# Pairing the head-strip gathers and rebalancing the SBUF buffers of the attention stack and the FFN tail

A Trainium2 kernel in Tile, reviewed for correctness before it was run.

## The reference

~~~python
import numpy as np
import jax
import jax.numpy as jnp
def _softmax(x, axis=-1):
    return jax.nn.softmax(x, axis=axis)
def _gelu(x):
    return jax.nn.gelu(x, approximate=True)
def _silu(x):
    return jax.nn.silu(x)
def _sigmoid(x):
    return jax.nn.sigmoid(x)
def _layernorm(x, axis=-1, eps=1e-05):
    m = jnp.mean(x, axis=axis, keepdims=True)
    v = jnp.var(x, axis=axis, keepdims=True)
    return (x - m) / jnp.sqrt(v + eps)
def _scatter_add(tgt, idx, src, axis=0):
    return tgt.at[idx].add(src)
def _segment_sum(src, seg, n):
    return jax.ops.segment_sum(src, seg, n)
kernel_name = 'mk_seq_preln_d1_jaxref_r8_0c1830'
def setup_inputs(seed: int=0):
    np.random.seed(seed)
    _w = jnp.asarray
    def _L0_attn_setup():
        import jax, jax.numpy as jnp
        import numpy as np
        D, B, L, E, H, F = (6, 4, 256, 128, 16, 512)
        DH = E // H
        DECAY = 16.0
        CSCALE = 1.0
        EPS = 1e-05
        def _ln(x, w, b):
            m = jnp.mean(x, axis=-1, keepdims=True)
            v = jnp.mean(jnp.square(x - m), axis=-1, keepdims=True)
            return (x - m) * jax.lax.rsqrt(v + EPS) * w + b
        key = jax.random.key(seed)
        ks = jax.random.split(key, 10)
        s = 0.02
        f32 = jnp.float32
        return {'x': jax.random.normal(ks[0], (B, L, E), f32), 'Wq': jax.random.normal(ks[1], (D, E, E), f32) * s, 'Wk': jax.random.normal(ks[2], (D, E, E), f32) * s, 'bq': jnp.zeros((D, E), f32), 'bk': jnp.zeros((D, E), f32), 'ln1_w': jnp.ones((D, E), f32), 'ln1_b': jnp.zeros((D, E), f32), 'ln2_w': jnp.ones((D, E), f32), 'ln2_b': jnp.zeros((D, E), f32), 'ln3_w': jnp.ones((D, E), f32), 'ln3_b': jnp.zeros((D, E), f32), 'W1': jax.random.normal(ks[3], (D, F, E), f32) * s, 'b1': jnp.zeros((D, F), f32), 'W2': jax.random.normal(ks[4], (D, E, F), f32) * s, 'b2': jnp.zeros((D, E), f32)}
    _L0_attn_in = _L0_attn_setup()
    def _L0_ffn_setup():
        import jax, jax.numpy as jnp
        import numpy as np
        D_IN, D_HID = (128, 512)
        def _ternary(key, shape):
            return jax.random.randint(key, shape, -1, 2).astype(jnp.float32)
        def _tlin(x, w, s):
            return jnp.einsum('bsi,oi->bso', x, w) * s
        key = jax.random.key(seed)
        ks = jax.random.split(key, 12)
        inv = lambda fan: 1.0 / np.sqrt(fan).astype(np.float32)
        return {'x': jax.random.normal(ks[0], (4, 256, D_IN), dtype=jnp.float32), 'w1_w': _ternary(ks[1], (D_HID, D_IN)), 'w1_s': jax.random.uniform(ks[2], (D_HID,), dtype=jnp.float32) * inv(D_IN), 'w2_w': _ternary(ks[3], (D_HID, D_IN)), 'w2_s': jax.random.uniform(ks[4], (D_HID,), dtype=jnp.float32) * inv(D_IN), 'h1_w': _ternary(ks[5], (D_HID, D_HID)), 'h1_s': jax.random.uniform(ks[6], (D_HID,), dtype=jnp.float32) * inv(D_HID), 'h2_w': _ternary(ks[7], (D_HID, D_HID)), 'h2_s': jax.random.uniform(ks[8], (D_HID,), dtype=jnp.float32) * inv(D_HID), 'w3_w': _ternary(ks[9], (D_IN, D_HID)), 'w3_s': jax.random.uniform(ks[10], (D_IN,), dtype=jnp.float32) * inv(D_HID)}
    _L0_ffn_in = _L0_ffn_setup()
    _d = {'L0_attn_x': _L0_attn_in['x'], 'L0_attn_Wq': _L0_attn_in['Wq'], 'L0_attn_Wk': _L0_attn_in['Wk'], 'L0_attn_bq': _L0_attn_in['bq'], 'L0_attn_bk': _L0_attn_in['bk'], 'L0_attn_ln1_w': _L0_attn_in['ln1_w'], 'L0_attn_ln1_b': _L0_attn_in['ln1_b'], 'L0_attn_ln2_w': _L0_attn_in['ln2_w'], 'L0_attn_ln2_b': _L0_attn_in['ln2_b'], 'L0_attn_ln3_w': _L0_attn_in['ln3_w'], 'L0_attn_ln3_b': _L0_attn_in['ln3_b'], 'L0_attn_W1': _L0_attn_in['W1'], 'L0_attn_b1': _L0_attn_in['b1'], 'L0_attn_W2': _L0_attn_in['W2'], 'L0_attn_b2': _L0_attn_in['b2'], 'L0_ffn_w1_w': _L0_ffn_in['w1_w'], 'L0_ffn_w1_s': _L0_ffn_in['w1_s'], 'L0_ffn_w2_w': _L0_ffn_in['w2_w'], 'L0_ffn_w2_s': _L0_ffn_in['w2_s'], 'L0_ffn_h1_w': _L0_ffn_in['h1_w'], 'L0_ffn_h1_s': _L0_ffn_in['h1_s'], 'L0_ffn_h2_w': _L0_ffn_in['h2_w'], 'L0_ffn_h2_s': _L0_ffn_in['h2_s'], 'L0_ffn_w3_w': _L0_ffn_in['w3_w'], 'L0_ffn_w3_s': _L0_ffn_in['w3_s']}
    _x0 = _d['L0_attn_x']
    _d['L0_attn_x'] = jax.random.normal(jax.random.fold_in(jax.random.key(seed), 1), (8, 512, 128), dtype=_x0.dtype)
    del _x0
    return _d
def reference(L0_attn_x, L0_attn_Wq, L0_attn_Wk, L0_attn_bq, L0_attn_bk, L0_attn_ln1_w, L0_attn_ln1_b, L0_attn_ln2_w, L0_attn_ln2_b, L0_attn_ln3_w, L0_attn_ln3_b, L0_attn_W1, L0_attn_b1, L0_attn_W2, L0_attn_b2, L0_ffn_w1_w, L0_ffn_w1_s, L0_ffn_w2_w, L0_ffn_w2_s, L0_ffn_h1_w, L0_ffn_h1_s, L0_ffn_h2_w, L0_ffn_h2_s, L0_ffn_w3_w, L0_ffn_w3_s):
    def _L0_attn_ref(x, Wq, Wk, bq, bk, ln1_w, ln1_b, ln2_w, ln2_b, ln3_w, ln3_b, W1, b1, W2, b2):
        import jax, jax.numpy as jnp
        import numpy as np
        D, B, L, E, H, F = (6, 4, 256, 128, 16, 512)
        DH = E // H
        DECAY = 16.0
        CSCALE = 1.0
        EPS = 1e-05
        def _ln(x, w, b):
            m = jnp.mean(x, axis=-1, keepdims=True)
            v = jnp.mean(jnp.square(x - m), axis=-1, keepdims=True)
            return (x - m) * jax.lax.rsqrt(v + EPS) * w + b
        seq = x.shape[1]
        pos = jnp.arange(seq)
        rel = jnp.exp(-jnp.abs(pos[:, None] - pos[None, :]).astype(x.dtype) / DECAY)
        inv_sqrt_d = 1.0 / np.sqrt(DH)
        def layer(h, p):
            wq, wk, bq_, bk_, l1w, l1b, l2w, l2b, l3w, l3b, w1, b1_, w2, b2_ = p
            bh, sl, _ = h.shape
            q = (h @ wq.T + bq_).reshape(bh, sl, H, DH)
            k = (h @ wk.T + bk_).reshape(bh, sl, H, DH)
            scores = jnp.einsum('blhd,bmhd->bhlm', q, k) * inv_sqrt_d
            w_avg = jax.nn.softmax(scores, axis=-1).mean(axis=1)
            new_w = jax.nn.softmax(CSCALE * w_avg + rel[None], axis=-1)
            sa = jnp.einsum('blm,bme->ble', new_w, h)
            h1 = _ln(h + sa, l1w, l1b)
            h2 = _ln(h1, l2w, l2b)
            ff = jax.nn.relu(h2 @ w1.T + b1_) @ w2.T + b2_
            return (_ln(h2 + ff, l3w, l3b), None)
        out, _ = jax.lax.scan(layer, x, (Wq, Wk, bq, bk, ln1_w, ln1_b, ln2_w, ln2_b, ln3_w, ln3_b, W1, b1, W2, b2))
        return out
    def _L0_ffn_ref(x, w1_w, w1_s, w2_w, w2_s, h1_w, h1_s, h2_w, h2_s, w3_w, w3_s):
        import jax, jax.numpy as jnp
        import numpy as np
        D_IN, D_HID = (128, 512)
        def _ternary(key, shape):
            return jax.random.randint(key, shape, -1, 2).astype(jnp.float32)
        def _tlin(x, w, s):
            return jnp.einsum('bsi,oi->bso', x, w) * s
        h = jax.nn.silu(_tlin(x, w1_w, w1_s)) * _tlin(x, w2_w, w2_s)
        h = jax.nn.gelu(_tlin(h, h1_w, h1_s), approximate=False)
        h = jax.nn.gelu(_tlin(h, h2_w, h2_s), approximate=False)
        return _tlin(h, w3_w, w3_s)
    x = L0_attn_x
    x = x + _L0_attn_ref(_layernorm(x, axis=-1), L0_attn_Wq, L0_attn_Wk, L0_attn_bq, L0_attn_bk, L0_attn_ln1_w, L0_attn_ln1_b, L0_attn_ln2_w, L0_attn_ln2_b, L0_attn_ln3_w, L0_attn_ln3_b, L0_attn_W1, L0_attn_b1, L0_attn_W2, L0_attn_b2)
    x = x + _L0_ffn_ref(_layernorm(x, axis=-1), L0_ffn_w1_w, L0_ffn_w1_s, L0_ffn_w2_w, L0_ffn_w2_s, L0_ffn_h1_w, L0_ffn_h1_s, L0_ffn_h2_w, L0_ffn_h2_s, L0_ffn_w3_w, L0_ffn_w3_s)
    return x
_drawn_inputs = setup_inputs
def setup_inputs(seed=0):
    import zlib
    import numpy as np
    out = dict(_drawn_inputs(seed))
    spreads = {'L0_attn_bq': (0.0, 0.1),
     'L0_attn_bk': (0.0, 0.1),
     'L0_attn_ln1_w': (1.0, 0.2),
     'L0_attn_ln1_b': (0.0, 0.1),
     'L0_attn_ln2_w': (1.0, 0.2),
     'L0_attn_ln2_b': (0.0, 0.1),
     'L0_attn_ln3_w': (1.0, 0.2),
     'L0_attn_ln3_b': (0.0, 0.1),
     'L0_attn_b1': (0.0, 0.1),
     'L0_attn_b2': (0.0, 0.1)}
    factors = {}
    for name, (base, spread) in spreads.items():
        noise = np.random.default_rng([zlib.crc32(name.encode()), seed]).standard_normal(out[name].shape)
        drawn = base * np.exp(spread * noise) if base else spread * noise
        out[name] = jnp.asarray(drawn.astype(out[name].dtype))
    for name, factor in factors.items():
        out[name] = (out[name] * factor).astype(out[name].dtype)
    return out
~~~

## The kernel before

This version passed the check below.

~~~python
import math
from contextlib import ExitStack
import concourse.bass as bass
import concourse.tile as tile
from concourse import mybir
from concourse.masks import make_identity
from concourse._compat import with_exitstack
F32 = mybir.dt.float32
F32R = mybir.dt.float32r
I32 = mybir.dt.int32
AF = mybir.ActivationFunctionType
ALU = mybir.AluOpType
AX = mybir.AxisListType
PSUM = bass.MemoryType.PSUM
P = 128
H = 16
STRIPS = 4
PER_STRIP = H // STRIPS
QB = 32
DECAY = 16.0
EPS = 1e-5
LOW12 = -(1 << 12)
ROWS = ["ln1_w", "ln1_b", "ln2_w", "ln2_b", "ln3_w", "ln3_b", "b2"]
@with_exitstack
def attn_stack_then_ffn(ctx: ExitStack, tc: tile.TileContext, a: dict, out: bass.AP):
    nc = tc.nc
    ctx.enter_context(tc.manual_schedule())
    x = a["x"]
    B, L, E = x.shape
    D = a["bq_col"].shape[1]
    F = a["w1t"].shape[2]
    HID = a["f_w1t"].shape[1]
    assert E == P and L == 512
    LC = L // P
    FC = F // P
    HC = HID // P
    NB = P // QB
    ISD = 1.0 / math.sqrt(E // H)
    EW = E + 4
    const = ctx.enter_context(tc.tile_pool(name="const", bufs=1))
    wts = ctx.enter_context(tc.tile_pool(name="wts", bufs=1))
    state = ctx.enter_context(tc.tile_pool(name="state", bufs=1))
    proj = ctx.enter_context(tc.tile_pool(name="proj", bufs=2))
    epool = ctx.enter_context(tc.tile_pool(name="e", bufs=4))
    work = ctx.enter_context(tc.tile_pool(name="work", bufs=2))
    small = ctx.enter_context(tc.tile_pool(name="small", bufs=6))
    ps_big = ctx.enter_context(tc.tile_pool(name="ps_big", bufs=6, space=PSUM))
    ps_fix = ctx.enter_context(tc.tile_pool(name="ps_fix", bufs=1, space=PSUM))
    ps_one = ctx.enter_context(tc.tile_pool(name="ps_one", bufs=1, space=PSUM))
    ident = const.tile([P, P], F32, name="ident")
    make_identity(nc, ident)
    one_head = const.tile([P, PER_STRIP], F32, name="one_head")
    nc.vector.tensor_reduce(
        one_head, ident.rearrange("p (i j d) -> p j i d", i=STRIPS, j=PER_STRIP), AX.XY, ALU.add
    )
    mask = const.tile([P, PER_STRIP, QB], F32, name="mask")
    nc.vector.tensor_copy(mask, one_head.unsqueeze(2).to_broadcast([P, PER_STRIP, QB]))
    pick = const.tile([P, QB], F32, name="pick")
    nc.vector.tensor_reduce(
        pick, ident.rearrange("p (j l) -> p l j", j=PER_STRIP), AX.X, ALU.add
    )
    neg_half = const.tile([P, LC], F32, name="neg_half")
    nc.vector.memset(neg_half, -0.5)
    eps = const.tile([P, LC], F32, name="eps")
    nc.vector.memset(eps, EPS)
    decay = const.tile([P, 2 * LC - 1, P], F32, name="decay")
    nc.gpsimd.iota(
        decay, pattern=[[P, 2 * LC - 1], [-1, P]], base=-(LC - 1) * P, channel_multiplier=1,
        allow_small_or_imprecise_dtypes=True,
    )
    nc.scalar.activation(decay, decay, AF.Abs)
    nc.scalar.activation(decay, decay, AF.Exp, scale=-1.0 / DECAY)
    nc.scalar.activation(decay, decay, AF.Exp)
    hs = []
    for b in range(B):
        hs.append(state.tile([P, LC, EW], F32, tag=f"h{b}", name=f"h{b}"))
        nc.vector.memset(hs[b][:, :, E : E + 1], 1.0)
    x_in = {}
    def load_x(b, n):
        t = state.tile([P, LC, E], F32, tag="x", name=f"x_{n}", bufs=3)
        nc.sync.dma_start(t, x[b].rearrange("(c p) e -> p c e", p=P))
        return t
    for b in range(2):
        x_in[b] = load_x(b, f"in{b}")
    lay = {}
    def load_layer(d):
        qk = wts.tile([P, 2, E], F32, tag="wqk", name=f"wqk_{d}", bufs=2)
        nc.sync.dma_start(qk, a["wqk"][d].rearrange("t e o -> e t o"))
        w1 = wts.tile([P, F], F32, tag="w1", name=f"w1_{d}", bufs=2)
        nc.sync.dma_start(w1, a["w1t"][d])
        w2 = wts.tile([P, FC, E], F32, tag="w2", name=f"w2_{d}", bufs=2)
        nc.sync.dma_start(w2, a["w2t"][d].rearrange("(c p) e -> p c e", p=P))
        r = wts.tile([P, len(ROWS), E], F32, tag="rows", name=f"rows_{d}", bufs=2)
        nc.sync.dma_start(
            r.rearrange("p k e -> p (k e)"),
            a["rows"][d].rearrange("k e -> (k e)").partition_broadcast(P),
        )
        rows = {name: r[:, k, :] for k, name in enumerate(ROWS)}
        b2s = wts.tile([P, E], F32, tag="b2s", name=f"b2s_{d}", bufs=2)
        nc.gpsimd.tensor_tensor(b2s, rows["ln2_b"], rows["b2"], ALU.add)
        rows["b2s"] = b2s
        lay[d] = (qk, w1, w2, rows)
    cols = {}
    for name, shape in (
        ("bq_col", [P, D]), ("bk_col", [P, D]), ("b1_col", [P, D * FC]),
        ("ln2w_col", [P, D]), ("ln2b_col", [P, D]), ("f_w1s_col", [P, HC]),
        ("f_w2s_col", [P, HC]), ("f_h1s_col", [P, HC]), ("f_h2s_col", [P, HC]),
    ):
        cols[name] = wts.tile(shape, F32, tag=name, name=name)
        nc.scalar.dma_start(cols[name], a[name])
    load_layer(0)
    fw1 = wts.tile([P, HID], F32, name="fw1")
    fw2 = wts.tile([P, HID], F32, name="fw2")
    fh1 = wts.tile([P, HC, HID], F32, name="fh1")
    fh2 = wts.tile([P, HC, HID], F32, name="fh2")
    fw3 = wts.tile([P, HC, E], F32, name="fw3")
    fw3s = wts.tile([P, E], F32, name="fw3s")
    def load_ffn():
        nc.sync.dma_start(fw1, a["f_w1t"])
        nc.sync.dma_start(fw2, a["f_w2t"])
        nc.sync.dma_start(fh1, a["f_h1t"].rearrange("(c p) o -> p c o", p=P))
        nc.sync.dma_start(fh2, a["f_h2t"].rearrange("(c p) o -> p c o", p=P))
        nc.sync.dma_start(fw3, a["f_w3t"].rearrange("(c p) o -> p c o", p=P))
        nc.sync.dma_start(fw3s, a["f_w3s"].partition_broadcast(P))
    bqs = wts.tile([P, D], F32, name="bqs")
    nc.vector.tensor_scalar_mul(bqs, cols["bq_col"], ISD)
    acc = ps_fix.tile([P, L], F32, name="acc")
    def one(shape, n):
        return ps_one.tile(shape, F32, tag="one", name=n)
    def ring(shape, n):
        return ps_big.tile(shape, F32, tag="big", name=n)
    def row(t):
        return t.unsqueeze(1).to_broadcast([P, LC, E])
    class Norm:
        def __init__(self, src, dst, n):
            self.src, self.dst = src, dst
            self.st = small.tile([P, LC, 6], F32, tag="st", name=f"st_{n}")
            self.mv = small.tile([P, LC, 2], F32, tag="mv", name=f"mv_{n}")
            self.rs = small.tile([P, LC], F32, tag="rs", name=f"rs_{n}")
        def stats(self, lo, hi):
            for c in range(lo, hi):
                nc.vector.bn_stats(self.st[:, c, :], self.src[:, c, :])
        def aggregate(self):
            for c in range(LC):
                nc.vector.bn_aggr(self.mv[:, c, :], self.st[:, c, :])
            nc.gpsimd.tensor_tensor(self.rs, self.mv[:, :, 1], eps, ALU.add)
            nc.gpsimd.tensor_tensor(self.rs, self.rs, neg_half, ALU.pow)
        def centre(self):
            nc.gpsimd.tensor_tensor(
                self.dst, self.src, self.mv[:, :, 0:1].to_broadcast([P, LC, E]), ALU.subtract
            )
        def scale(self):
            nc.gpsimd.tensor_tensor(
                self.dst, self.dst, self.rs.unsqueeze(2).to_broadcast([P, LC, E]), ALU.mult
            )
    def transpose(pt, src):
        for c in range(LC):
            nc.tensor.transpose(pt[:, c * P : (c + 1) * P], src[:, c, :], ident)
    def transposed(src, n):
        pt = one([P, L], f"pt_{n}")
        transpose(pt, src)
        return pt
    units = [(d, b) for d in range(D) for b in range(B)]
    U = len(units)
    PAIRS = LC * STRIPS * 2
    class Unit:
        def __init__(self, u):
            self.u = u
            self.d, self.b = units[u]
            self.n = f"{self.d}_{self.b}"
            self.h = hs[self.b]
            self.stacks = {}
        def norm_in(self):
            self.ln = Norm(x_in.pop(self.b), self.h[:, :, 0:E], f"in{self.b}")
        def turn_h(self, pt):
            transpose(pt, self.h[:, :, 0:E])
            self.hT = work.tile([P, L], F32, tag="hT", name=f"hT_{self.n}")
            return lambda: nc.scalar.copy(self.hT, pt)
        def project_k(self):
            d = self.d
            pk = one([P, L], f"pk_{self.n}")
            self.kT = work.tile([P, L], F32, tag="kT", name=f"kT_{self.n}", bufs=1)
            nc.tensor.matmul(pk, lay[d][0][:, 1, :], self.hT, start=True, stop=True)
            return lambda: nc.scalar.activation(
                self.kT, pk, AF.Identity, bias=cols["bk_col"][:, d : d + 1]
            )
        def project_q(self):
            d = self.d
            pq = one([P, L], f"pq_{self.n}")
            self.qT = work.tile([P, L], F32, tag="qT", name=f"qT_{self.n}", bufs=1)
            nc.tensor.matmul(pq, lay[d][0][:, 0, :], self.hT, start=True, stop=True)
            return lambda: nc.scalar.activation(
                self.qT, pq, AF.Identity, bias=bqs[:, d : d + 1], scale=ISD
            )
        def split(self, t, w):
            hi = work.tile([P, L], F32, tag=f"hi{w}", name=f"hi{w}_{self.n}", bufs=1)
            lo = work.tile([P, L], F32, tag=f"lo{w}", name=f"lo{w}_{self.n}", bufs=1)
            nc.vector.tensor_scalar(hi.bitcast(I32), t.bitcast(I32), LOW12, None, ALU.bitwise_and)
            nc.gpsimd.tensor_tensor(lo, t, hi, ALU.subtract)
            return hi, lo
        def split_k(self):
            self.kparts = self.split(self.kT, "k")
        def split_q(self):
            self.qparts = self.split(self.qT, "q")
        def stack_k(self):
            self.ks = proj.tile([P, STRIPS, L], F32, tag="ks", name=f"ks_{self.n}")
            for c in range(4):
                for i in range(STRIPS):
                    nc.sync.dma_start(
                        self.ks[32 * c : 32 * c + 32, i, :],
                        self.kparts[c % 2][32 * i : 32 * i + 32, :],
                    )
        def mask_q(self, two, k, lc):
            key = two, k
            if lc == 2 * two:
                self.stacks[key] = work.tile(
                    [P, 2, NB, PER_STRIP, QB], F32, tag=f"m{k}", name=f"m{k}_{self.n}_{two}", bufs=1
                )
            m = self.stacks[key]
            part = self.qparts[k][:, lc * P : (lc + 1) * P].rearrange("p (n l) -> p n l", l=QB)
            nc.gpsimd.tensor_tensor(
                m[:, lc - 2 * two],
                part.unsqueeze(2).to_broadcast([P, NB, PER_STRIP, QB]),
                mask.unsqueeze(1).to_broadcast([P, NB, PER_STRIP, QB]),
                ALU.mult,
            )
        def stack_q(self, two, k):
            if k == 0:
                self.stacks[two] = proj.tile(
                    [P, STRIPS, 2, NB * P], F32, tag="qs", name=f"qs_{self.n}_{two}"
                )
            m = self.stacks.pop((two, k))
            for c in (2 * k, 2 * k + 1):
                for i in range(STRIPS):
                    nc.sync.dma_start(
                        self.stacks[two][32 * c : 32 * c + 32, i].rearrange("p a q -> p (a q)"),
                        m[32 * i : 32 * i + 32].rearrange("p a n j l -> p (a n j l)"),
                    )
        def norm_a(self):
            self.ln = Norm(self.z1, self.z1, f"a{self.n}")
        def affine_a(self, k):
            rows = lay[self.d][3]
            if k == 0:
                nc.gpsimd.tensor_tensor(self.z1, self.z1, row(rows["ln1_w"]), ALU.mult)
            else:
                nc.gpsimd.tensor_tensor(self.z1, self.z1, row(rows["ln1_b"]), ALU.add)
        def norm_b(self):
            self.v = work.tile([P, LC, E], F32, tag="u", name=f"u_{self.n}", bufs=1)
            self.ln = Norm(self.z1, self.v, f"b{self.n}")
        def affine_b(self, k):
            rows = lay[self.d][3]
            if k == 0:
                self.z3 = work.tile([P, LC, E], F32, tag="z3", name=f"z3_{self.n}")
                nc.gpsimd.tensor_tensor(self.z3, self.v, row(rows["ln2_w"]), ALU.mult)
            else:
                nc.gpsimd.tensor_tensor(self.z3, self.z3, row(rows["b2s"]), ALU.add)
        def turn_u(self, pt):
            transpose(pt, self.v)
            self.uT = work.tile([P, L], F32, tag="uT", name=f"uT_{self.n}", bufs=1)
            d = self.d
            return lambda: nc.scalar.activation(
                self.uT, pt, AF.Identity,
                bias=cols["ln2b_col"][:, d : d + 1], scale=cols["ln2w_col"][:, d : d + 1],
            )
        def hidden(self, f):
            w1 = lay[self.d][1]
            if f == 0:
                self.g = work.tile([P, FC, L], F32, tag="g", name=f"g_{self.n}", bufs=1)
            pf = one([P, L], f"pf_{self.n}_{f}")
            nc.tensor.matmul(pf, w1[:, f * P : (f + 1) * P], self.uT, start=True, stop=True)
            k = self.d * FC + f
            return lambda: nc.scalar.activation(
                self.g[:, f, :], pf, AF.Relu, bias=cols["b1_col"][:, k : k + 1]
            )
        def mlp_out(self, half):
            w2 = lay[self.d][2]
            self.py = one([P, 2, E], f"py_{self.n}_{half}")
            for k in range(2):
                c = 2 * half + k
                for f in range(FC):
                    nc.tensor.matmul(
                        self.py[:, k, :], self.g[:, f, c * P : (c + 1) * P], w2[:, f, :],
                        start=(f == 0), stop=(f == FC - 1),
                    )
        def mlp_add(self, half):
            part = self.z3[:, 2 * half : 2 * half + 2, :]
            nc.vector.tensor_tensor(part, self.py, part, ALU.add)
        def norm_c(self):
            self.ln = Norm(self.z3, self.z3, f"c{self.n}")
        def affine_c(self, k):
            rows = lay[self.d][3]
            if k == 0:
                nc.gpsimd.tensor_tensor(self.z3, self.z3, row(rows["ln3_w"]), ALU.mult)
            else:
                nc.gpsimd.tensor_tensor(self.h[:, :, 0:E], self.z3, row(rows["ln3_b"]), ALU.add)
    class Group:
        def __init__(self, unit, lc, turn):
            self.unit, self.lc, self.turn = unit, lc, turn
            self.n = f"{unit.n}_{lc}_{turn}"
            self.e = epool.tile([P, NB, L], F32, tag="e", name=f"e_{self.n}")
            self.zs = small.tile([P, NB], F32, tag="zs", name=f"zs_{self.n}")
        def scores(self, half):
            un, i = self.unit, self.turn
            qs = un.stacks[self.lc // 2][:, i, self.lc % 2, :]
            ps, top = [], []
            for s in range(2):
                nb = 2 * half + s
                ps.append(ring([P, L], f"ps_{self.n}_{nb}"))
                top.append(small.tile([P, 1], F32, tag="top", name=f"top_{self.n}_{nb}", bufs=12))
                nc.tensor.matmul(
                    ps[s],
                    qs[:, nb * P : (nb + 1) * P].bitcast(F32R),
                    un.ks[:, i, :].bitcast(F32R),
                    start=True, stop=True,
                )
            def peak():
                for s in range(2):
                    nc.vector.tensor_reduce(top[s], ps[s], AX.X, ALU.max, negate=True)
            def exps():
                for s in range(2):
                    nb = 2 * half + s
                    nc.scalar.activation(
                        self.e[:, nb, :], ps[s], AF.Exp, bias=top[s],
                        accum_out=self.zs[:, nb : nb + 1],
                    )
            return peak, exps
        def weights(self):
            r = small.tile([P, NB], F32, tag="r", name=f"r_{self.n}")
            nc.vector.reciprocal(r, self.zs)
            self.rp = small.tile([P, NB, QB], F32, tag="rp", name=f"rp_{self.n}", bufs=4)
            nc.gpsimd.tensor_tensor(
                self.rp,
                pick.unsqueeze(1).to_broadcast([P, NB, QB]),
                r.unsqueeze(2).to_broadcast([P, NB, QB]),
                ALU.mult,
            )
        def gather(self):
            for nb in range(NB):
                nc.tensor.matmul(
                    acc[nb * QB : (nb + 1) * QB, :], self.rp[:, nb, :], self.e[:, nb, :],
                    start=(self.turn == 0), stop=(self.turn == STRIPS - 1),
                )
        def mix_exp(self):
            self.w = work.tile([P, LC, P], F32, tag="w", name=f"w_{self.n}")
            nc.scalar.activation(
                self.w.rearrange("p c l -> p (c l)"), acc, AF.Exp, scale=1.0 / H
            )
        def mix_turn(self):
            self.pt = transposed(self.w, f"w{self.n}")
        def mix_decay(self):
            lc = self.lc
            self.wT = work.tile([P, LC, P], F32, tag="wT", name=f"wT_{self.n}")
            nc.vector.tensor_tensor(
                self.wT.rearrange("p c l -> p (c l)"), self.pt,
                decay[:, LC - 1 - lc : 2 * LC - 1 - lc, :].rearrange("p c l -> p (c l)"), ALU.mult,
            )
        def mix_values(self):
            self.po = one([P, E + 1], f"po_{self.n}")
            for c in range(LC):
                nc.tensor.matmul(
                    self.po, self.wT[:, c, :], self.unit.h[:, c, 0 : E + 1],
                    start=(c == 0), stop=(c == LC - 1),
                )
        def mix_end(self):
            un, lc = self.unit, self.lc
            rw = small.tile([P, 1], F32, tag="rw", name=f"rw_{self.n}")
            nc.vector.reciprocal(rw, self.po[:, E : E + 1])
            nc.vector.scalar_tensor_tensor(
                un.z1[:, lc, :], self.po[:, 0:E], rw, un.h[:, lc, 0:E], ALU.mult, ALU.add
            )
    PE_, DVE_, ACT_, RING_ = range(4)
    later = {}
    def at(step, place, fn):
        later.setdefault((step, place), []).append(fn)
    def first(step, place, fn):
        later.setdefault((step, place), []).insert(0, fn)
    def pending(step, place):
        for fn in later.pop((step, place), ()):
            fn()
    obj = [Unit(u) for u in range(U)]
    def matmuls(step, fn):
        at(step, PE_, lambda: at(step, ACT_, fn()))
    def norm_steps(base, un, make, s0, s1, s2, s3, s4):
        at(base + s0, DVE_, lambda: (make(), un.ln.stats(0, 2)))
        at(base + s1, DVE_, lambda: un.ln.stats(2, LC))
        at(base + s2, DVE_, lambda: un.ln.aggregate())
        at(base + s3, DVE_, lambda: un.ln.centre())
        at(base + s4, DVE_, lambda: un.ln.scale())
    def plan_turns(u):
        def run():
            rest = []
            if 0 <= u + 2 < U:
                rest.append(obj[u + 2].turn_h(ring([P, L], f"pt_h{u + 2}")))
            if 0 <= u - 1 < U:
                rest.append(obj[u - 1].turn_u(ring([P, L], f"pt_u{u - 1}")))
            return lambda: [fn() for fn in rest]
        at(u * PAIRS + PAIRS - 1, RING_, run)
    def plan_before(un):
        t = un.u * PAIRS
        if un.d == 0:
            norm_steps(t - 2 * PAIRS, un, un.norm_in, 9, 14, 26, 28, 29)
        s = t - PAIRS
        matmuls(s + 3, un.project_k)
        matmuls(s + 5, un.project_q)
        at(s + 5, DVE_, un.split_k)
        at(s + 8, DVE_, un.split_q)
        at(s + 6, DVE_, un.stack_k)
        for k, lc, step in ((0, 0, 18), (0, 1, 19), (1, 0, 20), (1, 1, 21)):
            at(s + step, DVE_, lambda k=k, lc=lc: un.mask_q(0, k, lc))
            at(t + 2 * k + lc, DVE_, lambda k=k, lc=lc: un.mask_q(1, k, 2 + lc))
        for k, step in ((0, 19), (1, 21)):
            at(s + step, DVE_, lambda k=k: un.stack_q(0, k))
            at(t + 2 * k + 1, DVE_, lambda k=k: un.stack_q(1, k))
    def plan_after(un):
        s = (un.u + 1) * PAIRS
        norm_steps(s, un, un.norm_a, 11, 12, 13, 14, 15)
        at(s + 16, DVE_, lambda: un.affine_a(0))
        at(s + 17, DVE_, lambda: un.affine_a(1))
        norm_steps(s, un, un.norm_b, 19, 20, 22, 23, 24)
        at(s + 25, DVE_, lambda: un.affine_b(0))
        at(s + 26, DVE_, lambda: un.affine_b(1))
        s += PAIRS
        for f, step in enumerate((11, 13, 19, 21)):
            matmuls(s + step, lambda f=f: un.hidden(f))
        for half, step in enumerate((27, 29)):
            at(s + step, PE_, lambda half=half: un.mlp_out(half))
            at(s + step, DVE_, lambda half=half: un.mlp_add(half))
        norm_steps(s, un, un.norm_c, 28, 30, PAIRS, PAIRS + 9, PAIRS + 10)
        at(s + PAIRS + 11, DVE_, lambda: un.affine_c(0))
        at(s + PAIRS + 12, DVE_, lambda: un.affine_c(1))
    def plan_group(gr, s):
        first(s + 2, DVE_, gr.weights)
        first(s + 5, PE_, gr.gather)
        if gr.turn == STRIPS - 1:
            at(s + 5, ACT_, gr.mix_exp)
            at(s + 8, PE_, gr.mix_turn)
            at(s + 8, DVE_, gr.mix_decay)
            at(s + 10, PE_, gr.mix_values)
            at(s + 10, DVE_, gr.mix_end)
    def step_rest(s):
        pending(s, PE_)
        pending(s, DVE_)
        pending(s, ACT_)
    def step_ring(s):
        for fn in later.pop((s, RING_), ()):
            fn()()
    for s in range(-2 * PAIRS, 0):
        if s % PAIRS == 0:
            u = s // PAIRS + 2
            plan_before(obj[u])
            plan_turns(u - 2)
        step_rest(s)
        step_ring(s)
    for u, un in enumerate(obj):
        un.z1 = work.tile([P, LC, E], F32, tag="z1", name=f"z1_{un.n}")
        if u + 2 < B:
            x_in[u + 2] = load_x(u + 2, f"in{u + 2}")
        if un.b == 4 and un.d + 1 < D:
            load_layer(un.d + 1)
        if u == U - B:
            load_ffn()
            xs = {0: load_x(0, "out0")}
        if u + 2 < U:
            plan_before(obj[u + 2])
        plan_turns(u)
        plan_after(un)
        for pr in range(PAIRS):
            s = u * PAIRS + pr
            lc, turn, half = pr // 8, (pr // 2) % STRIPS, pr % 2
            if half == 0:
                gr = Group(un, lc, turn)
            peak, exps = gr.scores(half)
            if half == 1:
                plan_group(gr, s)
            pending(s, PE_)
            peak()
            pending(s, DVE_)
            pending(s, ACT_)
            exps()
            step_ring(s)
    plan_turns(U)
    ready = {}
    left = iter(sorted({s for s, _ in later}))
    def finish(upto):
        for s in left:
            step_rest(s)
            step_ring(s)
            if s >= upto:
                return
    def gated_in(b):
        xb = xs.pop(b)
        nc.gpsimd.tensor_tensor(xb, xb, hs[b][:, :, 0:E], ALU.add)
        if b + 1 < B:
            xs[b + 1] = load_x(b + 1, f"out{b + 1}")
        v = work.tile([P, LC, E], F32, tag="vf", name=f"v_{b}", bufs=1)
        ln = Norm(xb, v, f"f{b}")
        ln.stats(0, LC)
        ln.aggregate()
        ln.centre()
        ln.scale()
        yield
        vT = work.tile([P, L], F32, tag="hT", name=f"vT_{b}")
        pt = transposed(v, f"v{b}")
        nc.scalar.copy(vT, pt)
        ready[b] = (xb, vT)
    def gated(b):
        xb, vT = ready.pop(b)
        ahead = gated_in(b + 1) if b + 1 < B else iter(())
        gg = epool.tile([P, HC, L], F32, tag="e", name=f"fg_{b}")
        for o in range(HC):
            sl = slice(o * P, (o + 1) * P)
            p1, p2 = ring([P, L], f"p1_{b}_{o}"), ring([P, L], f"p2_{b}_{o}")
            nc.tensor.matmul(p1, fw1[:, sl], vT, start=True, stop=True)
            nc.tensor.matmul(p2, fw2[:, sl], vT, start=True, stop=True)
            sil = work.tile([P, L], F32, tag="w", name=f"sil_{b}_{o}")
            nc.scalar.activation(sil, p1, AF.Silu, scale=cols["f_w1s_col"][:, o : o + 1])
            nc.vector.scalar_tensor_tensor(
                gg[:, o, :], p2, cols["f_w2s_col"][:, o : o + 1], sil, ALU.mult, ALU.mult
            )
            yield
        for wt, sc, nm in ((fh1, "f_h1s_col", "h1"), (fh2, "f_h2s_col", "h2")):
            g2 = epool.tile([P, HC, L], F32, tag="e", name=f"{nm}_{b}")
            for o in range(HC):
                ph = ring([P, L], f"p{nm}_{b}_{o}")
                for c in range(HC):
                    nc.tensor.matmul(
                        ph, wt[:, c, o * P : (o + 1) * P], gg[:, c, :],
                        start=(c == 0), stop=(c == HC - 1),
                    )
                nc.scalar.activation(g2[:, o, :], ph, AF.Gelu, scale=cols[sc][:, o : o + 1])
                if (nm, o) in (("h1", HC - 1), ("h2", HC - 1)):
                    next(ahead, None)
                yield
            gg = g2
        po = ring([P, LC, E], f"fo_{b}")
        for c in range(LC):
            for k in range(HC):
                nc.tensor.matmul(
                    po[:, c, :], gg[:, k, c * P : (c + 1) * P], fw3[:, k, :],
                    start=(k == 0), stop=(k == HC - 1),
                )
        y = work.tile([P, LC, E], F32, tag="z1", name=f"y_{b}")
        nc.vector.tensor_tensor(y, po, fw3s.unsqueeze(1).to_broadcast([P, LC, E]), ALU.mult)
        nc.gpsimd.tensor_tensor(y, y, xb, ALU.add)
        nc.sync.dma_start(out[b].rearrange("(c p) e -> p c e", p=P), y)
    for _ in gated_in(0):
        pass
    for b in range(B):
        for _ in gated(b):
            if b < B - 3:
                for s in left:
                    step_rest(s)
                    step_ring(s)
                    break
        if b == B - 4:
            finish(1 << 30)
def _laid_out(inputs):
    import numpy as np
    A = {k: np.asarray(v) for k, v in inputs.items()}
    def col(v):
        return v.reshape(-1, P).T
    n = "L0_attn_"
    f = "L0_ffn_"
    got = {
        "x": A[n + "x"],
        "wqk": np.stack([A[n + "Wq"].transpose(0, 2, 1), A[n + "Wk"].transpose(0, 2, 1)], 1),
        "w1t": A[n + "W1"].transpose(0, 2, 1),
        "w2t": A[n + "W2"].transpose(0, 2, 1),
        "bq_col": col(A[n + "bq"]),
        "bk_col": col(A[n + "bk"]),
        "b1_col": col(A[n + "b1"]),
        "ln2w_col": col(A[n + "ln2_w"]),
        "ln2b_col": col(A[n + "ln2_b"]),
        "f_w1t": A[f + "w1_w"].T,
        "f_w2t": A[f + "w2_w"].T,
        "f_h1t": A[f + "h1_w"].T,
        "f_h2t": A[f + "h2_w"].T,
        "f_w3t": A[f + "w3_w"].T,
        "f_w1s_col": col(A[f + "w1_s"]),
        "f_w2s_col": col(A[f + "w2_s"]),
        "f_h1s_col": col(A[f + "h1_s"]),
        "f_h2s_col": col(A[f + "h2_s"]),
        "f_w3s": A[f + "w3_s"],
    }
    got["rows"] = np.stack([A[n + r] for r in ROWS], 1)
    return {k: np.ascontiguousarray(v) for k, v in got.items()}
def kernel(**inputs):
    import numpy as np
    import concourse.bacc as bacc
    from concourse.bass_utils import run_bass_kernel_spmd
    nc = bacc.Bacc("TRN2", target_bir_lowering=False, num_devices=1)
    laid = _laid_out(inputs)
    arrays, args = {}, {}
    for name, v in laid.items():
        arrays[f"in_{name}"] = v
        args[name] = nc.dram_tensor(
            f"in_{name}", v.shape, mybir.dt.from_np(v.dtype), kind="ExternalInput"
        ).ap()
    shape = laid["x"].shape
    out = nc.dram_tensor("out_0", shape, mybir.dt.float32, kind="ExternalOutput").ap()
    with tile.TileContext(nc) as tc:
        attn_stack_then_ffn(tc, args, out)
    r = run_bass_kernel_spmd(nc, [arrays], core_ids=[0])
    return r.results[0]["out_0"]
~~~

## The change

The change issues the gather matmuls of two neighbouring groups together, so that TensorE switches less often between score matmuls and gathers. The `e` and `rp` tiles must then live longer, so `e` gets a fifth buffer and `rp` gets six, and `mix_exp` moves one step later. To pay for this, `x`, `hT` and `w` each give up a buffer, the tail's `v` shares the tag `u` instead of owning `vf`, and `sil` moves from `w` to `wT`. The next residual load in `gated_in` is moved to the end so that `x` needs fewer buffers.

~~~diff
--- before.py
+++ after.py
@@ -40,9 +40,9 @@
     const = ctx.enter_context(tc.tile_pool(name="const", bufs=1))
     wts = ctx.enter_context(tc.tile_pool(name="wts", bufs=1))
     state = ctx.enter_context(tc.tile_pool(name="state", bufs=1))
     proj = ctx.enter_context(tc.tile_pool(name="proj", bufs=2))
-    epool = ctx.enter_context(tc.tile_pool(name="e", bufs=4))
+    epool = ctx.enter_context(tc.tile_pool(name="e", bufs=5))
     work = ctx.enter_context(tc.tile_pool(name="work", bufs=2))
     small = ctx.enter_context(tc.tile_pool(name="small", bufs=6))
     ps_big = ctx.enter_context(tc.tile_pool(name="ps_big", bufs=6, space=PSUM))
     ps_fix = ctx.enter_context(tc.tile_pool(name="ps_fix", bufs=1, space=PSUM))
@@ -76,9 +76,9 @@
         hs.append(state.tile([P, LC, EW], F32, tag=f"h{b}", name=f"h{b}"))
         nc.vector.memset(hs[b][:, :, E : E + 1], 1.0)
     x_in = {}
     def load_x(b, n):
-        t = state.tile([P, LC, E], F32, tag="x", name=f"x_{n}", bufs=3)
+        t = state.tile([P, LC, E], F32, tag="x", name=f"x_{n}", bufs=2)
         nc.sync.dma_start(t, x[b].rearrange("(c p) e -> p c e", p=P))
         return t
     for b in range(2):
         x_in[b] = load_x(b, f"in{b}")
@@ -173,9 +173,9 @@
         def norm_in(self):
             self.ln = Norm(x_in.pop(self.b), self.h[:, :, 0:E], f"in{self.b}")
         def turn_h(self, pt):
             transpose(pt, self.h[:, :, 0:E])
-            self.hT = work.tile([P, L], F32, tag="hT", name=f"hT_{self.n}")
+            self.hT = work.tile([P, L], F32, tag="hT", name=f"hT_{self.n}", bufs=1)
             return lambda: nc.scalar.copy(self.hT, pt)
         def project_k(self):
             d = self.d
             pk = one([P, L], f"pk_{self.n}")
@@ -326,9 +326,9 @@
             return peak, exps
         def weights(self):
             r = small.tile([P, NB], F32, tag="r", name=f"r_{self.n}")
             nc.vector.reciprocal(r, self.zs)
-            self.rp = small.tile([P, NB, QB], F32, tag="rp", name=f"rp_{self.n}", bufs=4)
+            self.rp = small.tile([P, NB, QB], F32, tag="rp", name=f"rp_{self.n}", bufs=6)
             nc.gpsimd.tensor_tensor(
                 self.rp,
                 pick.unsqueeze(1).to_broadcast([P, NB, QB]),
                 r.unsqueeze(2).to_broadcast([P, NB, QB]),
@@ -340,9 +340,9 @@
                     acc[nb * QB : (nb + 1) * QB, :], self.rp[:, nb, :], self.e[:, nb, :],
                     start=(self.turn == 0), stop=(self.turn == STRIPS - 1),
                 )
         def mix_exp(self):
-            self.w = work.tile([P, LC, P], F32, tag="w", name=f"w_{self.n}")
+            self.w = work.tile([P, LC, P], F32, tag="w", name=f"w_{self.n}", bufs=1)
             nc.scalar.activation(
                 self.w.rearrange("p c l -> p (c l)"), acc, AF.Exp, scale=1.0 / H
             )
         def mix_turn(self):
@@ -427,13 +427,17 @@
             at(s + step, DVE_, lambda half=half: un.mlp_add(half))
         norm_steps(s, un, un.norm_c, 28, 30, PAIRS, PAIRS + 9, PAIRS + 10)
         at(s + PAIRS + 11, DVE_, lambda: un.affine_c(0))
         at(s + PAIRS + 12, DVE_, lambda: un.affine_c(1))
-    def plan_group(gr, s):
+    def plan_group(pair, gr, s):
         first(s + 2, DVE_, gr.weights)
-        first(s + 5, PE_, gr.gather)
+        pair.append(gr)
+        if len(pair) == 2:
+            two = tuple(pair)
+            pair.clear()
+            first(s + 5, PE_, lambda: [x.gather() for x in two])
         if gr.turn == STRIPS - 1:
-            at(s + 5, ACT_, gr.mix_exp)
+            at(s + 6, ACT_, gr.mix_exp)
             at(s + 8, PE_, gr.mix_turn)
             at(s + 8, DVE_, gr.mix_decay)
             at(s + 10, PE_, gr.mix_values)
             at(s + 10, DVE_, gr.mix_end)
@@ -450,8 +454,9 @@
             plan_before(obj[u])
             plan_turns(u - 2)
         step_rest(s)
         step_ring(s)
+    pair = []
     for u, un in enumerate(obj):
         un.z1 = work.tile([P, LC, E], F32, tag="z1", name=f"z1_{un.n}")
         if u + 2 < B:
             x_in[u + 2] = load_x(u + 2, f"in{u + 2}")
@@ -470,9 +475,9 @@
             if half == 0:
                 gr = Group(un, lc, turn)
             peak, exps = gr.scores(half)
             if half == 1:
-                plan_group(gr, s)
+                plan_group(pair, gr, s)
             pending(s, PE_)
             peak()
             pending(s, DVE_)
             pending(s, ACT_)
@@ -489,21 +494,21 @@
                 return
     def gated_in(b):
         xb = xs.pop(b)
         nc.gpsimd.tensor_tensor(xb, xb, hs[b][:, :, 0:E], ALU.add)
-        if b + 1 < B:
-            xs[b + 1] = load_x(b + 1, f"out{b + 1}")
-        v = work.tile([P, LC, E], F32, tag="vf", name=f"v_{b}", bufs=1)
+        v = work.tile([P, LC, E], F32, tag="u", name=f"v_{b}", bufs=1)
         ln = Norm(xb, v, f"f{b}")
         ln.stats(0, LC)
         ln.aggregate()
         ln.centre()
         ln.scale()
         yield
-        vT = work.tile([P, L], F32, tag="hT", name=f"vT_{b}")
+        vT = work.tile([P, L], F32, tag="hT", name=f"vT_{b}", bufs=1)
         pt = transposed(v, f"v{b}")
         nc.scalar.copy(vT, pt)
         ready[b] = (xb, vT)
+        if b + 1 < B:
+            xs[b + 1] = load_x(b + 1, f"out{b + 1}")
     def gated(b):
         xb, vT = ready.pop(b)
         ahead = gated_in(b + 1) if b + 1 < B else iter(())
         gg = epool.tile([P, HC, L], F32, tag="e", name=f"fg_{b}")
@@ -511,9 +516,9 @@
             sl = slice(o * P, (o + 1) * P)
             p1, p2 = ring([P, L], f"p1_{b}_{o}"), ring([P, L], f"p2_{b}_{o}")
             nc.tensor.matmul(p1, fw1[:, sl], vT, start=True, stop=True)
             nc.tensor.matmul(p2, fw2[:, sl], vT, start=True, stop=True)
-            sil = work.tile([P, L], F32, tag="w", name=f"sil_{b}_{o}")
+            sil = work.tile([P, L], F32, tag="wT", name=f"sil_{b}_{o}")
             nc.scalar.activation(sil, p1, AF.Silu, scale=cols["f_w1s_col"][:, o : o + 1])
             nc.vector.scalar_tensor_tensor(
                 gg[:, o, :], p2, cols["f_w2s_col"][:, o : o + 1], sil, ALU.mult, ALU.mult
             )
~~~

## The check

The check is the build for the chip, then a run in the instruction-level simulator with its race detector on. The run must end, and the outputs must be finite and agree with the reference within bounds. The ways it can end:

A. it passes
B. a data race: two accesses to the same memory (SBUF, PSUM or DRAM) that nothing orders, a PSUM bank conflict among them
C. a semaphore race: a wait that different increments can meet, or an increment or clear that is not ordered with a wait and can change what the wait sees
D. deadlock or hang: instructions wait on each other for ever, whether the build finds the cycle, the simulator stops, or the run times out
E. NaN or inf turns up in an output or on the way
F. wrong values: finite, but they differ from the reference by more than the check allows
G. a read of memory that was never written or still holds another tile's data, or an access out of bounds
H. the build refuses the kernel: no space, an operand or instruction that the hardware rules do not allow, or a check of the builder such as low-precision accumulation
I. the chip stops the program with an error

## The review, before the run

**Space.** With 32-byte padding, the earlier version sums to 210,912 bytes per partition. The change adds 8,192 (`e`) and 1,024 (`rp`) and removes four times 2,048, which gives 211,936. The Trainium skill's SBUF page leaves about 208 KiB (212,992), so it fits with roughly 1 KiB to spare.

**Paired gather.** Group g first writes `e` in `exps` at step 2g. A pair g, g+1 is gathered at step 2g+8, before that step's `exps`. At most four `e` tiles are live in the main loop.
- In the tail, `fg_0` joins groups 764 to 767, which makes exactly five.
- `rp` peaks at three of its six buffers.
- There are sixteen groups per unit, so pairs are always turns (0,1) and (2,3) of one `lc`. Accumulation order and the `start`/`stop` flags in `acc` are unchanged.
- `mix_exp` reads `acc` at s+6. The next `start=True` gather comes at s+9.

**`w`, `hT`, `wT`.** `w` lives from s+6 to s+8 and recurs every 8 steps, so one buffer is enough. `hT` lives from t-33 to t-27 with a period of 32. In the tail, `vT_{b+1}` is written after the last read of `vT_b`. `sil` is short-lived beside at most one `wT`.

**`x` with two buffers.** Input loads are safe: each tile is last read at offset 28 of a 32-step unit. In the tail, `out2` is loaded at the second `next(ahead, None)` of `gated(0)`. At that point `out0` still awaits `nc.gpsimd.tensor_tensor(y, y, xb, ALU.add)` and `out1` is live. The load sits on the sync queue, and nothing that frees `out0` is queued behind it. With engines advancing independently this is only a stall; with strictly global code order it would already block.

**`u` with one buffer: the least trusted place.** Two users now share one slot: `self.v` in `norm_b`, and `v = work.tile([P, LC, E], F32, tag="u", name=f"v_{b}", bufs=1)`. The tail interleaves leftover steps with `gated(b)`, so the order must be counted.

Let r = s - 1536. The leftover steps are 0, 1, 4, 5, 7, 9–17, 19–32, 41 and so on. Each `gated(b)` yields 12 times, so `gated(0)` consumes steps 0 through 15. `gated(1)` then consumes 16, 17, 19, 20, 21, 22, 23 on its first seven yields.

For unit 47, `norm_steps(s, un, un.norm_b, 19, 20, 22, 23, 24)` gives:
- `centre`, the first write of its `v`, at r=23;
- `scale` at r=24;
- `affine_b(0)`, which reads `v`, at r=25;
- `turn_u`, the last read, at r=31.

The seventh yield of `gated(1)` therefore runs unit 47's `centre`, which takes the only `u` slot. The generator resumes at `h1`, o=3, and calls `next(ahead, None)`. That runs `gated_in(2)` as far as `ln.centre()`, a GpSimd write to `v_2` in the same tag. Only on the next yield does step r=24 issue unit 47's `scale`, also on GpSimd.

The GpSimd order is then: unit 47 `centre`, `v_2` `centre`, `v_2` `scale`, unit 47 `scale`, `affine_b(0)`. The second instruction waits for release of unit 47's `v`, and that release needs the fourth and fifth instructions and the later transpose. The code runs under `tc.manual_schedule()`, which appears to keep each engine's order, so the wait closes on itself. The private `vf` buffer kept the two tiles apart before.

`v_0` and `v_1` are clear of this: unit 46's `v` is released at r=-1, and `v_1` is transposed before r=15. Only `v_2` meets unit 47's tile.

**Numerics.** Formulas and accumulation order are unchanged, so no NaN or value drift is expected. The dependency tracker orders the accesses, so a race is unlikely.

The remaining doubt is whether the scheduler may move unit 47's `scale` ahead of the blocked write. In that case the kernel would pass with a stall.

Chances: A 9%, B 1%, C 1%, D 83%, E 1%, F 1%, G 2%, H 2%, I 0%.

Forecast: D.

## The result

The version deadlocked.

~~~text
DeadlockException: Deadlock detected!
Tile x_out3_35469 (needed by I-35470, InstDMACopy from kernel.py::81) is waiting for a slot of tag 'x' of pool 'state' (bufs=2); all of that tag's slots are held by x_out1_35124, x_out2_35305.
Tile v_2_35407 (needed by I-35421, InstTensorTensor from kernel.py::149) is waiting for a slot of tag 'u' of pool 'work' (bufs=1); all of that tag's slots are held by u_5_7_35355.
If the tiles on a line above must be live at the same time, raise bufs= for their tag or give some of them another tag.
  line 606, in kernel: with tile.TileContext(nc) as tc:
~~~

## The repair

A later version passed the same check. Against the failing version:

~~~diff
--- before.py
+++ after.py
@@ -464,7 +464,7 @@
             load_layer(un.d + 1)
         if u == U - B:
             load_ffn()
-            xs = {0: load_x(0, "out0")}
+            xs = {b: load_x(b, f"out{b}") for b in range(2)}
         if u + 2 < U:
             plan_before(obj[u + 2])
         plan_turns(u)
@@ -495,7 +495,7 @@
     def gated_in(b):
         xb = xs.pop(b)
         nc.gpsimd.tensor_tensor(xb, xb, hs[b][:, :, 0:E], ALU.add)
-        v = work.tile([P, LC, E], F32, tag="u", name=f"v_{b}", bufs=1)
+        v = work.tile([P, LC, E], F32, tag="m0", name=f"v_{b}", bufs=1)
         ln = Norm(xb, v, f"f{b}")
         ln.stats(0, LC)
         ln.aggregate()
@@ -506,8 +506,6 @@
         pt = transposed(v, f"v{b}")
         nc.scalar.copy(vT, pt)
         ready[b] = (xb, vT)
-        if b + 1 < B:
-            xs[b + 1] = load_x(b + 1, f"out{b + 1}")
     def gated(b):
         xb, vT = ready.pop(b)
         ahead = gated_in(b + 1) if b + 1 < B else iter(())
@@ -548,6 +546,8 @@
         nc.vector.tensor_tensor(y, po, fw3s.unsqueeze(1).to_broadcast([P, LC, E]), ALU.mult)
         nc.gpsimd.tensor_tensor(y, y, xb, ALU.add)
         nc.sync.dma_start(out[b].rearrange("(c p) e -> p c e", p=P), y)
+        if b + 2 < B:
+            xs[b + 2] = load_x(b + 2, f"out{b + 2}")
     for _ in gated_in(0):
         pass
     for b in range(B):
~~~

## Which parts matter

Each of these was run through the same check:

- only the part of the repair at lines 467 to 467 (from `xs = {0: load_x(0, "out0")}`) of the failing version: deadlocked, as before
- only the part of the repair at lines 498 to 498 (from `v = work.tile([P, LC, E], F32, tag="u", name=f"v_{b}", bufs=1)`) of the failing version: passed the check
- only the part of the repair at lines 551 to 551 (from `for _ in gated_in(0):`) of the failing version: deadlocked, as before

## Why

The fault is the shared slot in `v = work.tile([P, LC, E], F32, tag="u", name=f"v_{b}", bufs=1)`. Before the change the tail's `v` had its own tag `vf`. Now it competes with `self.v`, the tile `norm_b` makes under the same tag with one buffer. The tail issues leftover layer steps between the yields of `gated(b)`, so the two lifetimes can cross.

Count steps as r = s - 1536. With B = 8 and D = 6 there are 48 units, and `u_5_7` belongs to unit 47. The first twelve leftover steps are r = 0, 1, 4, 5, 7 and 9 to 15. `gated(0)` yields twelve times and consumes exactly those. `gated(1)` then runs r = 16, 17, 19, 20, 21, 22 and 23 on its first seven yields.

The code order from there is as follows:

1. At r = 23, unit 47's `centre` makes the first write to `u_5_7` and takes the only `u` slot.
2. `gated(1)` resumes at `h1`, o = 3, and calls `next(ahead, None)`. `gated_in(2)` issues its add, statistics, `centre` and `scale`. That `centre` is the first write to `v_2`, the `InstTensorTensor` the message names.
3. At r = 24, unit 47's `scale` updates `u_5_7`.
4. At r = 25, `affine_b(0)` reads `u_5_7`.
5. At r = 31, `turn_u` transposes it on TensorE.

The holder's first write comes before the waiter, but its remaining accesses come after it. `v_2` needs the slot, so it waits for events 3 to 5. Unit 47's `scale` is a GpSimd instruction behind the blocked `v_2` write, and nothing moved it ahead. The wait can never end.

The message's `x` line is a consequence. The load of `x_out3` stands at the end of `gated_in(2)`, reached at `h2`, o = 3 of `gated(1)`. Its slots are held by `x_out1` and `x_out2`. `x_out1` is last read by `nc.gpsimd.tensor_tensor(y, y, xb, ALU.add)` at the end of `gated(1)`, later in code order and behind the stuck GpSimd instruction. With GpSimd moving, that add completes without needing `x_out3`, so the load merely waits.

The runs of parts decide this. Only the repair of line 498, which moves `v` to tag `m0`, passed, with the `x` loads left as they were. The change to `xs = {b: load_x(b, f"out{b}") for b in range(2)}` alone still deadlocked. So did the added `xs[b + 2] = load_x(b + 2, f"out{b + 2}")` alone. Both leave `u` shared.

Line 498 is a real cure. The slot of `m0` belongs to the masked queries. Its last user is `stack_q(1, 0)` of unit 47, planned at that unit's own step 1, before the tail begins, and no leftover step touches it. An `m0` tile holds 4,096 bytes per partition and `v` needs 2,048, so the tag does not grow. Successive `v` tiles do not overlap, because each is transposed before the next is written.

The other lines place each residual load after the last read of an older `x` tile in code order. They have no part in curing this deadlock. Removing the load from `gated_in` was not run alone. The messages of the two failing partial runs are not printed, so whether they again named both tags is not settled, nor is any effect of those lines on speed.

## On a chip

The build stopped, so no program reached a chip. If these waits were emitted as they stand, the kernel would hang there too: the Trainium skill's page "PSUM — Partial Sum Buffer" calls GpSimdE's queue strict FIFO, so unit 47's `scale` could not pass the blocked write. No run on a chip is shown.

## The review in hindsight

The review forecast D and named the right tile pair. The deciding step was counting leftover steps against yields: "The seventh yield of `gated(1)` therefore runs unit 47's `centre`, which takes the only `u` slot." From there it listed the GpSimd order and showed that the release needed instructions behind the waiter. The tool message names the same pair, `v_2` and `u_5_7`.

It was also right to separate the `x` ring from the `u` ring. It called the early `x` load "only a stall", and the run with line 498 alone, which passed with that load in place, agrees that it does not deadlock. It worked this out for `out2` only and did not say that `x_out3` would be stuck behind the `u` cycle, though this does not affect the forecast.

Its doubt about whether the scheduler might move unit 47's `scale` forward was reasonable from the code alone; the result closed it.

## What to carry to other kernels

When a tile is moved onto another tile's tag to save space, list all accesses of both in the order in which the code issues them, including work interleaved by generators or step tables. With one buffer, no remaining access of the older tile, nor anything such an access waits for, may sit behind the newer tile's first write in an engine's order; here the last access was on TensorE, but the `scale` it needed was behind that write on GpSimd. When a deadlock message names several tags, find the wait that closes on itself: here the `x` wait no longer deadlocked once the `u` sharing was removed. A load placed before its slot's release in code order did not deadlock here, where the releasing instruction depended neither on the load nor on anything queued behind it.
